# A change to a kernel

A Trainium2 kernel in raw Bass. Each change is traced through the code before it is run; then its result is given, and at the end why.

## The inputs

From the reference program:

~~~python
kernel_name = 'mk_flamingo_gated_d4_seqx_r8_b01a31'
~~~

The reference program's inputs, by name, type and shape:

~~~text
x: float32 [2, 512, 128]
ctx_768: float32 [2, 154, 96]
mask_1x1xSxS2_bk0: bool [1, 1, 512, 154]
g_xattn: float32 [4]
g_ffn: float32 [4]
L0_xattn_Wq: float32 [128, 1024]
L0_xattn_Wk: float32 [96, 1024]
L0_xattn_Wv: float32 [96, 1024]
L0_xattn_Wo: float32 [1024, 128]
L0_xattn_bo: float32 [128]
L0_ffn_weight: float32 [128, 128]
L0_ffn_bias: float32 [128]
L1_xattn_ln_gamma: float32 [128]
L1_xattn_ln_beta: float32 [128]
L1_xattn_Wq: float32 [128, 1024]
L1_xattn_Wkv: float32 [96, 2048]
L1_xattn_Wo: float32 [1024, 128]
L1_xattn_bo: float32 [128]
L1_ffn_sim_matrix: float32 [128, 16]
L1_ffn_gates: float32 [16]
L1_ffn_q_proj: float32 [16, 128, 64]
L1_ffn_k_proj: float32 [16, 128, 64]
L1_ffn_v_proj: float32 [16, 128, 64]
L1_ffn_o_proj: float32 [16, 64, 128]
L2_xattn_Wq: float32 [128, 128]
L2_xattn_Wk: float32 [128, 96]
L2_xattn_Wv: float32 [128, 96]
L2_xattn_Wo: float32 [128, 128]
L2_xattn_bo: float32 [128]
L2_ffn_shared_up: float32 [2, 64, 128]
L2_ffn_shared_down: float32 [2, 128, 64]
L2_ffn_routed_up: float32 [16, 64, 128]
L2_ffn_routed_down: float32 [16, 128, 64]
L2_ffn_router_w: float32 [16, 128]
L3_xattn_w_q: float32 [128, 128]
L3_xattn_b_q: float32 [128]
L3_xattn_w_k: float32 [96, 128]
L3_xattn_b_k: float32 [128]
L3_xattn_w_v: float32 [96, 128]
L3_xattn_b_v: float32 [128]
L3_xattn_w_o: float32 [128, 128]
L3_xattn_b_o: float32 [128]
L3_ffn_W_r: float32 [128, 128]
L3_ffn_W_k: float32 [128, 128]
L3_ffn_W_v: float32 [128, 128]
L3_ffn_mu_r: float32 [128]
L3_ffn_mu_k: float32 [128]
~~~

## The kernel

This version passes the check below. Parts that the changes do not touch are left out, as marked.

~~~python
import numpy as np
import concourse.bass as bass
from concourse import mybir
from concourse.alu_op_type import AluOpType as ALU
F32 = mybir.dt.float32
BF16 = mybir.dt.bfloat16
F16 = mybir.dt.float16
FP8 = mybir.dt.float8e4
U8 = mybir.dt.uint8
ACT = mybir.ActivationFunctionType
AX = mybir.AxisListType
P = 128
B, SEQ, C = 2, 512, 128
TILES = B * SEQ // P
TPB = SEQ // P
KEYS, KPAD = 154, 160
KREM = KPAD - P
CTX = 96
NE = 16
# ... lines 20 to 24 left out
UNITS = [h // 4 for h in HEADS]
UNIT0 = [TILES * sum(UNITS[:l]) for l in range(4)]
# ... lines 27 to 31 left out
    at = 0
# ... lines 33 to 53 left out
def build(nc, x, w128, w96, rows, mask, cf32, cbf, out):
    def sb(name, shape, dt=F32):
        return nc.alloc_sbuf_tensor(name, shape, dt)
# ... lines 57 to 60 left out
    X = sb("X", [P, TILES, C])
# ... lines 62 to 70 left out
    half = sb("half", [P, 1])
    G = [sb(f"G{s}", [P, B, 16, KEYS]) for s in range(2)]
    VOM = [sb(f"VOM{s}", [P, B, 16, C]) for s in range(2)]
    VOR = [sb(f"VOR{s}", [P, B, 4, C]) for s in range(2)]
    WOM = sb("WOM", [P, 5, 4 * C])
    KT = sb("KT", [P, 2, B, KPAD])
    VT = sb("VT", [P, 2, B, KPAD])
# ... lines 78 to 100 left out
    w8T = sb("w8T", [P, C], BF16)
    u16 = sb("u16", [P, 2, C], F16)
    ub = sb("ub", [P, 2, C])
# ... lines 104 to 110 stand in the diff
    T3 = sb("T3", [96, 2, SEQ], BF16)
    t3a = sb("t3a", [NE, SEQ])
    t3b = sb("t3b", [NE, SEQ], BF16)
    q1 = sb("q1", [64, SEQ])
    k1 = sb("k1", [64, SEQ])
    v1 = sb("v1", [P, TPB, 64])
# ... lines 117 to 122 left out
    bank = [psum[:, i, :] for i in range(8)]
    def w(name, n=None, off=0):
        at, size = W128[name]
        at += GROUP_SHIFT[max(i for i in range(4) if at >= GROUP_AT[i])]
        return w128_sb[:, at + off:at + off + (size if n is None else n)]
    def wc(name, n=None, off=0):
        at, size = W96[name]
        return w96_sb[0:CTX, at + off:at + off + (size if n is None else n)]
    at = W96["wk0"][0]
    ys, PC, PCT, ge = (w96_sb[:, at + i * 2 * SEQ:at + (i + 1) * 2 * SEQ].rearrange("p (s n) -> p s n", s=2) for i in range(4))
    def row(name):
        at, size = ROWS[name]
        return rows_sb[:, at:at + size]
    ident = cf_sb[:, 0:P]
# ... lines 137 to 147 left out
    names = ("warm_ready", "setup_pool", "mask_ready", "tgh_ready", "tg_ready", "botg_ready", "w8_step", "w8_ready",
             "kv_psum", "kt_sb", "vt_sb", "g_psum", "g_sb", "vo_psum", "vom_sb", "vor_sb", "wom_sb",
             "stats", "mvs", "ves", "rstds", "lnout", "fstats", "fmvs", "fves", "frstds", "flnout", "f0_upd", "f3_upd", "rwt_sb", "xt_psum", "xt_sb", "q_psum", "q_sb",
# ... lines 151 to 157 stand in the diff
    def ln_index(l, t, second=False):
        return [0, 8, 24, 32][l] + (2 * t + second if l == 1 else t)
    def dve_ln_stats(dve, n, src):
# ... lines 161 to 163 left out
    def pool_ln(pool, n):
        pool.wait_ge(S["mvs"], n + 1)
        pool.tensor_scalar(ve[:, n % 2, :], mv[:, n % 2, 1:2], LN_EPS, 1.0, ALU.add, ALU.mult).then_inc(S["ves"], 1)
        pool.wait_ge(S["ves"], n + 1)
        pool.tensor_tensor(rstd[:, n % 2, :], ve[:, n % 2, :], half[:, :], ALU.pow).then_inc(S["rstds"], 1)
    def dve_ln_apply(dve, n, src, dst):
        dve.wait_ge(S["rstds"], n + 1)
        dve.tensor_scalar(dst, src, mv[:, n % 2, 0:1], rstd[:, n % 2, :], ALU.subtract, ALU.mult).then_inc(S["lnout"], 1)
    def dve_f_stats(dve, l, t):
# ... lines 173 to 177 left out
        dve.bn_stats(st6f[:, n % 2, :], X[:, t, :]).then_inc(S["fstats"], 1)
        dve.wait_ge(S["fstats"], n + 1)
        dve.bn_aggr(mvf[:, n % 2, :], st6f[:, n % 2, :]).then_inc(S["fmvs"], 1)
    def pool_f_ln(pool, l, t):
        n = TILES * l + t
        pool.wait_ge(S["fmvs"], n + 1)
        pool.tensor_scalar(vef[:, n % 2, :], mvf[:, n % 2, 1:2], LN_EPS, 1.0, ALU.add, ALU.mult).then_inc(S["fves"], 1)
        pool.wait_ge(S["fves"], n + 1)
        pool.tensor_tensor(rstdf[:, n % 2, :], vef[:, n % 2, :], half[:, :], ALU.pow).then_inc(S["frstds"], 1)
    def dve_f_apply(dve, l, t):
# ... lines 188 to 194 left out
        dve.tensor_scalar(xf[:, n % 2, :], X[:, t, :], mvf[:, n % 2, 0:1], rstdf[:, n % 2, :], ALU.subtract, ALU.mult).then_inc(S["flnout"], 1)
    bank6_read = [(S["vom_sb"], 16)]
    def bank6(pe, sem_name, count):
        pe.wait_ge(*bank6_read[0])
        bank6_read[0] = (S[sem_name], count)
    KV0 = [0, 8, 16, 17, 18]
    WARM, WARM2 = 12, 2
    warm = sb("warm", [P, 512], BF16)
    HEAD2 = 8
    def pe_pre16(pe):
        def kv(n):
            l, blk = divmod(n, HEAD2)
# ... lines 207 to 214 left out
        for i in range(WARM):
            pe.matmul(bank[7][:, :], warm[:, 0:P], warm[:, :], start=True, stop=True)
        kv(0)
        for i in range(WARM2):
            pe.matmul(bank[7][:, :], warm[:, 0:P], warm[:, :], start=True, stop=True)
        for n in range(2 * HEAD2):
            l, blk = divmod(n, HEAD2)
            if l == 0 and blk % 4 == 0:
                pe.wait_ge(in_w0[blk // 4], 32)
            elif blk == 0:
# ... lines 225 to 228 left out
            for j in range(2):
                r = slice(64 * j, 64 * j + 64)
                mm = pe.matmul(bank[2 + j][:, 0:B * KEYS], w(f"wqT{l}", 128, 128 * blk)[r, :], KT[r, n % 2, :, 0:KEYS],
                               start=True, stop=True)
            mm.then_inc(S["g_psum"], 1)
# ... lines 234 to 245 left out
            for b in range(B):
                for j in range(2):
                    r = slice(64 * j, 64 * j + 64)
                    q = 32 * (2 * (blk % 2) + j)
                    mm = pe.matmul(bank[5 + 2 * j][q:q + 32, b * C:(b + 1) * C], VT[r, n % 2, b, P:KPAD],
                                   w(f"wo{l}", 128, 128 * blk)[r, :], start=True, stop=True)
            mm.then_inc(S["vo_psum"], 1)
# ... lines 253 to 278 left out
    def dve_setup(dve):
        dve.wait_ge(in_mask, 16)
        dve.tensor_scalar(maskb[:, :, :], mask_u8[:, :, :], -LOWEST, LOWEST, ALU.mult, ALU.add).then_inc(S["mask_ready"], 1)
# ... lines 282 to 286 left out
        dve.tensor_scalar(wt[2][:, 0:NE], sg[:, :], 1.0, None, ALU.add).then_inc(S["sg_1"], 1)
# ... lines 288 to 305 left out
        dve.tensor_tensor(w8T[:, :], wt[0][:, :], wt[1][:, :], ALU.add).then_inc(S["w8_ready"], 1)
# ... lines 307 to 335 left out
    def pe_pre1_unit(pe, l, k):
# ... lines 337 to 345 left out
        for j in range(4):
            mm = pe.matmul(bank[3][32 * j:32 * j + 32, 0:C], VT[:, n % 2, b, P:KPAD], WOM[:, WOM0[l] + g, j * C:(j + 1) * C], start=True, stop=True)
        mm.then_inc(S["vo_psum"], 1)
# ... lines 349 to 359 left out
    def pool_pre1_wo(pool):
        pool.wait_ge(in_w[3], 16)
        for l in (2, 3):
            hm = hm2 if l == 2 else hm3
            for g in range(UNITS[l]):
                last = pool.tensor_tensor(WOM[:, WOM0[l] + g, :].rearrange("p (h c) -> p h c", h=4),
# ... lines 366 to 368 left out
    def dve_pre1_kv(dve, l):
# ... lines 370 to 372 left out
        if l == 3:
            dve.tensor_scalar(VT[:, n % 2, :, :], vsrc, w("bv3"), None, ALU.add).then_inc(S["vt_sb"], 1)
        else:
            dve.tensor_copy(VT[:, n % 2, :, :], vsrc).then_inc(S["vt_sb"], 1)
    def pool_pre1_g(pool, l):
# ... lines 378 to 380 left out
        for b in range(B):
            last = pool.tensor_tensor(G[l % 2][:, b, 0:HEADS[l], :],
# ... lines 383 to 393 left out
    def pre1(eng, kind, b, i):
        part, l, k = PRE1[(b, i)]
        if kind == "pe" and i == START:
            eng.wait_ge(S["ys_ready"], (NE + 8) * b + NE)
# ... lines 398 to 411 left out
    def pe_scores(pe, l, t, g):
        u = UNIT0[l] + UNITS[l] * t + g
        a = TILES * l + t
        pe.wait_ge(S["exps"], u + 1)
        if g == 0:
            pe.wait_ge(S["q_sb"] if l >= 2 else S["xt_sb"], (a + 1) if l < 2 else (a - 2 * TILES + 1))
# ... lines 418 to 422 left out
        for i in range(2):
            dst = sview(u)[i][:, 0:2 * KEYS]
            h = 4 * g + 2 * i
            mm = pe.matmul(dst, lhs, G[l % 2][:, t // TPB, h:h + 2, :], start=True, stop=(l != 1))
            if l == 1:
                mm = pe.matmul(dst, identb, maskb[:, t % TPB, :].unsqueeze(1).to_broadcast([P, 2, KEYS]),
                               start=False, stop=True)
        mm.then_inc(S["scores"], 1)
    def dve_max(dve, l, t, g):
        u = UNIT0[l] + UNITS[l] * t + g
        dve.wait_ge(S["scores"], u + 1)
        dve.wait_ge(S["exps"], u + 1)
        last = dve.tensor_reduce((nmr if l == 1 else nm)[:, u % 2, :].rearrange("p (i h) -> p i h", i=2),
                                 psum[:, 2 * (u % 2):2 * (u % 2) + 2, 0:2 * KEYS].rearrange("p i (h k) -> p i h k", h=2), AX.X, ALU.max, negate=True)
        if l == 1:
            last.then_inc(S["rawmax"], 1)
            dve.wait_ge(S["rawmax"], u - UNIT0[1] + 1)
            last = dve.tensor_scalar(nm[:, u % 2, :], nmr[:, u % 2, :], MASKED_ROW, None, ALU.min)
        last.then_inc(S["negmax"], 1)
    def act_exp(act, l, t, g, half):
        u = UNIT0[l] + UNITS[l] * t + g
        if half == 0:
# ... lines 445 to 447 left out
        for j in (2 * half, 2 * half + 1):
            a = act.activation(E[:, u % 2, j, 0:KEYS], sview(u)[j // 2][:, (j % 2) * KEYS:(j % 2 + 1) * KEYS], ACT.Exp,
                               bias=nm[:, u % 2, j:j + 1], accum_out=rs[:, u % 2, j:j + 1])
        if half == 1:
            a.then_inc(S["exps"], 1)
    def dve_norm(dve, l, t, g):
        u = UNIT0[l] + UNITS[l] * t + g
        dve.wait_ge(S["exps"], u + 3)
# ... lines 456 to 458 left out
        r = rr[:, u % 2, :].unsqueeze(2)
        dve.tensor_tensor(NM[:, u % 2, :, :], E[:, u % 2, :, 0:P], r.to_broadcast([P, 4, P]), ALU.mult)
        dve.tensor_tensor(NR[:, u % 2, :, 0:KEYS - P], E[:, u % 2, :, P:KEYS], r.to_broadcast([P, 4, KEYS - P]), ALU.mult).then_inc(S["probs"], 1)
    def pe_turn(pe, l, t, g):
        u = UNIT0[l] + UNITS[l] * t + g
# ... lines 464 to 470 stand in the diff
    def act_pt(act, l, t, g):
        u = UNIT0[l] + UNITS[l] * t + g
        act.wait_ge(S["pt_psum"], u + 3)
        act.wait_ge(S["pv"], u + 1)
        act.activation(PT[:, u % 2, :, :], psum[:, 4:6, :].rearrange("p b q -> p (b q)")[:, 0:5 * P].rearrange("p (j q) -> p j q", j=5), ACT.Copy).then_inc(S["pt_sb"], 1)
    def pe_pv(pe, l, t, g):
        u = UNIT0[l] + UNITS[l] * t + g
# ... lines 478 to 485 left out
        pe.wait_ge(S["pt_sb"], u + 3)
# ... lines 487 to 492 left out
    def pool_xbias(pool, l, t):
# ... lines 494 to 497 left out
        pool.tensor_tensor(X[:, t, :], X[:, t, :], bo_tg[:, l, :], ALU.add).then_inc(S["xbias"], 1)
    def dve_xupd(dve, l, t):
        a = TILES * l + t
        dve.wait_ge(S["pv"], 2 + UNIT0[l] + UNITS[l] * (t + 1))
        dve.wait_ge(S["xbias"], a + 1)
        dve.scalar_tensor_tensor(X[:, t, :], bank[7][:, 0:C], tg[:, l:l + 1], X[:, t, :],
                                 ALU.mult, ALU.add).then_inc(S["xupd"], 1)
# ... lines 505 to 533 left out
    def pe_xT(pe, l, t):
# ... lines 535 to 538 left out
        pe.transpose(bank[6][:, 0:P], xn[:, t % 2, :], ident).then_inc(S["xt_psum"], 1)
    def act_xT(act, l, t):
        a = TILES * l + t
        act.wait_ge(S["xt_psum"], a + 3)
        if l < 2:
            if a >= 2:
                act.wait_ge(S["scores"], UNIT0[l] + UNITS[l] * t - UNITS[l] if t >= 1 else UNIT0[l] - UNITS[l - 1])
        elif a - 2 * TILES >= 2:
            act.wait_ge(S["q_psum"], a - 2 * TILES - 1)
        src = bank[6][:, 0:P]
        if l == 1:
            act.activation(xT[:, t % 2, :], src, ACT.Identity, bias=w("beta"), scale=w("gamma")).then_inc(S["xt_sb"], 1)
# ... lines 551 to 564 stand in the diff
    def act_q(act, l, t):
        if l < 2:
            return
        q = TILES * (l - 2) + t
        act.wait_ge(S["q_psum"], q + 1)
        if q >= 2:
            act.wait_ge(S["scores"], UNIT0[l] + UNITS[l] * (t - 1) if t >= 1 else UNIT0[l] - UNITS[l - 1])
        src = qbank(l, t)
        if l == 3:
            act.activation(qT[:, t % 2, :], src, ACT.Identity, bias=bq_s[:, :], scale=SCALE[l]).then_inc(S["q_sb"], 1)
        else:
            act.activation(qT[:, t % 2, :], src, ACT.Copy, scale=SCALE[l]).then_inc(S["q_sb"], 1)
    bq_s = sb("bq_s", [P, 1])
# ... lines 578 to 591 stand in the diff
                if kind == "act":
                    ((nothing, nothing, nothing, act_xT) if l == 1 else (nothing, nothing, act_xT, act_q))[p](eng, l, tile)
    def attention(layers, eng, kind, first, last):
        us = [(l, t, g) for l in layers for t in range(TILES) for g in range(UNITS[l])]
        n = len(us)
        per = UNITS[layers[0]]
        for i in range(first, n + last):
            if kind != "dve":
                prepare(eng, kind, layers, i)
                for at, l in enumerate(layers):
                    ahead(eng, kind, l, i - at * TILES * per)
                    gate(eng, kind, l, 0, i - at * TILES * per)
# ... lines 604 to 611 stand in the diff
                    pe_f3_v(eng, tile_at(3, i, 7))
                if 3 <= i < n + 3:
                    pe_pv(eng, *us[i - 3])
            if kind == "act":
                if 0 <= i < n:
# ... lines 617 to 624 stand in the diff
                if 4 <= i < n + 4 and us[i - 4][2] == per - 1:
                    dve_xupd(eng, *us[i - 4][0:2])
                prepare(eng, kind, layers, i)
                for at, l in enumerate(layers):
                    ahead(eng, kind, l, i - at * TILES * per)
                if 0 <= i < n:
                    dve_max(eng, *us[i])
                if 1 <= i < n + 1:
                    dve_norm(eng, *us[i - 1])
                for at, l in enumerate(layers):
                    gate(eng, kind, l, 0, i - at * TILES * per)
# ... lines 636 to 645 stand in the diff
        at = GATE[(l, b)]
        m = 2 * (l - 1) + b
        if i == at["norm"] and kind == "pool" and l == 1:
            pool_f1_norm(eng, b)
        if i == at["logits"] and kind == "pe":
            pe_logits(eng, l, b)
        if kind == "dve":
            for part, when in enumerate(at["a"]):
                if i == when and l == 1:
                    dve_gate1a(eng, b, part)
                elif i == when:
                    dve_gate2a(eng, b)
            for part, when in enumerate(at["b"]):
                if i == when and l == 1:
                    dve_gate1b(eng, b)
                elif i == when:
                    dve_gate2b(eng, b, part)
        if i == at["exp"] and kind == "act":
            (act_gate1 if l == 1 else act_gate2)(eng, b)
        if i == at["turn"]:
            if kind == "pe":
                pe_rwT(eng, m)
            if kind == "act":
                act_rwT(eng, m)
            if kind == "pool" and m != 2:
                pool_t3(eng, m)
        if i == at["place"] and kind == "dve":
            (dve_t3 if m == 2 else dve_t3_place)(eng, m)
# ... lines 674 to 676 left out
    def ahead(eng, kind, l, i):
        per = UNITS[l]
        def tile(at):
            return tile_at(l, i, at)
        if kind == "dve" and tile(0) is not None:
            dve_f_stats(eng, l, tile(0))
        if kind == "pool" and tile(0) is not None:
            pool_f_ln(eng, l, tile(0))
        if kind == "dve" and tile(1) is not None:
            dve_f_apply(eng, l, tile(1))
            if l == 0:
                dve_f0_fp8(eng, tile(1))
        turn = tile([5, 3, 2, 2][l])
        if kind == "pe" and turn is not None:
            (pe_f0_turn if l == 0 else pe_y)(eng, l, turn)
        if kind == "act" and turn is not None:
            (act_f0 if l == 0 else act_y)(eng, l, turn)
        if l == 0 and tile(6) is not None:
            if kind == "pe":
                pe_f0(eng, tile(6))
            if kind == "dve":
                dve_f0_out(eng, tile(6))
        if l == 1:
            sim_norm(eng, kind, i)
        if l == 3 and kind == "dve":
            if tile(8) is not None:
                dve_f3_out(eng, tile(8))
            if tile(6) is not None:
                dve_f3_square(eng, tile(6))
            if tile(3) is not None:
                dve_f3_mix(eng, tile(3))
        if l == 3 and kind == "pe" and tile(5) is not None:
            pe_f3_rk(eng, tile(5))
        if l == 3 and kind == "act" and tile(5) is not None:
            act_f3(eng, tile(5))
    def sim_norm(eng, kind, i):
        if kind == "dve" and i == 3:
            eng.wait_ge(in_w[2], 16)
            eng.tensor_tensor(wt[1][:, 0:NE], w("sim"), w("sim"), ALU.mult).then_inc(S["sim_sq"], 1)
            eng.memset(wt[0][:, :], 1.0).then_inc(S["sim_sq"], 1)
        if kind == "pe" and i == 4:
            eng.wait_ge(S["sim_sq"], 2)
            bank6(eng, "sim_ve", 1)
            eng.matmul(bank[6][:, 0:NE], wt[0][:, :], wt[1][:, 0:NE], start=True, stop=True).then_inc(S["sim_psum"], 1)
        if kind == "dve" and i == 4:
            eng.wait_ge(S["sim_psum"], 1)
            eng.memset(wt[3][:, 0:NE], -0.5)
            eng.tensor_scalar(wt[2][:, 0:NE], bank[6][:, 0:NE], 1e-24, None, ALU.max).then_inc(S["sim_ve"], 1)
        if kind == "pool" and i == 4:
            eng.wait_ge(S["sim_ve"], 1)
            eng.tensor_tensor(simN[:, :], wt[2][:, 0:NE], wt[3][:, 0:NE], ALU.pow).then_inc(S["sim_pw"], 1)
        if kind == "dve" and i == 6:
            eng.wait_ge(S["sim_pw"], 1)
            eng.tensor_tensor(simN[:, :], simN[:, :], w("sim"), ALU.mult).then_inc(S["sim_ready"], 1)
    def dve_f0_fp8(dve, t):
        dve.wait_ge(S["flnout"], t + 1)
        dve.tensor_copy(x8[:, t % 2, :], xf[:, t % 2, :], saturate=False).then_inc(S["f8"], 1)
# ... lines 734 to 737 left out
    def dve_f0_out(dve, t):
# ... lines 739 to 741 left out
        dve.tensor_tensor(ub[:, t % 2, :], u16[:, t % 2, :], row("ffn_bias"), ALU.add).then_inc(S["f0_b"], 1)
        dve.wait_ge(S["f0_b"], t + 1)
        dve.scalar_tensor_tensor(X[:, t, :], ub[:, t % 2, :], tg[:, 4:5], X[:, t, :], ALU.mult, ALU.add).then_inc(S["f0_upd"], 1)
# ... lines 745 to 760 left out
    def pe_y(pe, l, t):
# ... lines 762 to 764 left out
        pe.transpose(bank[6][:, 0:P], xf[:, t % 2, :], ident).then_inc(S["y_psum"], 1)
    def act_y(act, l, t):
# ... lines 767 to 769 left out
        act.activation(YT[:, b, 1 + i * P:1 + (i + 1) * P], bank[6][:, 0:P], ACT.Copy).then_inc(S["y_sb"], 1)
# ... lines 771 to 777 left out
    def pe_logits(pe, l, b):
# ... lines 779 to 783 left out
        bank6(pe, "gate", GATE_READ[m])
        for i in range(TPB):
            mm = pe.matmul(bank[6][:, i * NE:(i + 1) * NE], YT[:, b, 1 + i * P:1 + (i + 1) * P], weights, start=True, stop=True)
        mm.then_inc(S["lg_psum"], 1)
    GATE_READ = [1, 14, 28, 34]
    def pe_rwT(pe, m):
# ... lines 790 to 796 stand in the diff
        if m >= 1:
            act.wait_ge(S["t3_ready"], m)
# ... lines 799 to 803 left out
    def pool_t3(pool, m):
# ... lines 805 to 810 left out
        pool.tensor_tensor(t3a[:, :], t3c[:, :], t3h[:, :], ALU.subtract).then_inc(S["t3_pool"], 1)
# ... lines 812 to 814 left out
        pool.tensor_tensor(t3l[:, :], t3a[:, :], t3b[:, :], ALU.subtract).then_inc(S["t3_pool"], 1)
    def dve_t3_place(dve, m):
        dve.wait_ge(S["t3_pool"], 4 * [0, 1, 2, 2][m] + 4)
        if T3_READ[m]:
            dve.wait_ge(S["r_psum"], T3_READ[m])
# ... lines 820 to 822 left out
    def dve_t3(dve, m):
        dve.wait_ge(S["rwt_sb"], m + 1)
        dve.wait_ge(S["r_psum"], T3_READ[m])
# ... lines 826 to 828 left out
        dve.tensor_tensor(t3a[:, :], t3c[:, :], t3b[:, :], ALU.subtract).then_inc(S["t3_step"], 1)
# ... lines 830 to 833 left out
        dve.tensor_tensor(T3[64:64 + NE, m % 2, :], t3a[:, :], t3b[:, :], ALU.subtract).then_inc(S["t3_ready"], 1)
# ... lines 835 to 840 left out
    def gate_links(dve, at):
        step = [at]
        def link(ins):
            step[0] += 1
            ins.then_inc(S["gate"], 1)
            dve.wait_ge(S["gate"], step[0])
        return link
    def dve_gate1a(dve, b, part):
        link = gate_links(dve, 13 * b + (0, 3, 6)[part])
        lg, _, rp, fb, hard = (gt[i][:, :, :] for i in range(5))
        if part == 0:
# ... lines 852 to 857 left out
            link(dve.tensor_scalar(gt[6][:, :, :], lg, 0.0, None, ALU.max))
        if part == 1:
            for i in range(TPB):
                last = dve.max(m8[:, i, :], gt[0][:, i, :])
            link(last)
            link(dve.tensor_copy(mr[:, :, 0:2], m8[:, :, 0:2]))
            for i in range(TPB):
                last = dve.match_replace(gt[2][:, i, :], mr[:, i, :], gt[0][:, i, :], -3e38)
            link(last)
        if part == 2:
            link(dve.tensor_scalar(col[0][:, :, :], m8[:, :, 0:1], 0.0, None, ALU.is_le))
            link(dve.tensor_scalar(fb, rp, -1e38, None, ALU.is_lt))
            link(dve.tensor_tensor(rp, fb, col[0][:, :, :].to_broadcast([P, TPB, NE]), ALU.mult))
            link(dve.tensor_scalar(hard, lg, 0.0, None, ALU.is_gt))
            link(dve.tensor_tensor(fb, rp, hard, ALU.add))
    def dve_gate1b(dve, b):
        link = gate_links(dve, 13 * b + 11)
        ex, fb, wgt = (gt[i][:, :, :] for i in (1, 3, 5))
        dve.wait_ge(S["gate_act"], b + 1)
        link(dve.tensor_tensor(wgt, fb, ex, ALU.mult))
# ... lines 878 to 884 stand in the diff
    R1 = NE + 8
    def rbank(r):
        return bank[2 + r % 2]
    def pe_select(pe, r, sel, t3):
        pe.wait_ge(S["t3_ready"], t3)
        if r >= 2:
# ... lines 891 to 896 stand in the diff
                ahead(eng, kind, 1, 4 * TILES + 4 + e)
# ... lines 898 to 903 stand in the diff
        for e in range(NE):
            if e + 1 < NE:
                pe_select(pe, r0 + e + 1, sel1[:, e + 1, :], b + 1)
            if b == 0:
# ... lines 908 to 920 stand in the diff
            dve.wait_ge(S["r_psum"], r + 1)
            if NE * b + e >= 2:
                dve.wait_ge(S["qkv_psum"], NE * b + e - 1)
            dve.tensor_tensor(ys[:, e % 2, :], YT[:, b, 1:], rbank(r)[:, :], ALU.mult).then_inc(S["ys_ready"], 1)
            if b == 0:
# ... lines 926 to 942 stand in the diff
        pe.matmul(cbank(k)[:, i * P:(i + 1) * P], identb, causal, start=False, stop=True).then_inc(S["cs"], 1)
    def pe_f1_attn(pe, b):
        pre1(pe, "pe", b, START)
        pe_f1_scores(pe, b, 0)
        for i in range(TPB):
# ... lines 948 to 950 left out
            pe.wait_ge(S["cexp"], k + 1)
            if k >= 1:
                pe.wait_ge(S["ct_sb"], k)
            for j in range(i + 1):
                mm = pe.transpose(bank[1][:, j * P:(j + 1) * P], PC[:, k % 2, j * P:(j + 1) * P], ident)
            mm.then_inc(S["ct_psum"], 1)
            pre1(pe, "pe", b, i)
            pe.wait_ge(S["ct_sb"], k + 1)
            if k >= 1:
                pe.wait_ge(S["adup_ready"], k)
            for j in range(i + 1):
                mm = pe.matmul(bank[7][:, 0:64], PCT[:, k % 2, j * P:(j + 1) * P], v1[:, j, :], start=(j == 0), stop=(j == i))
            mm.then_inc(S["ca_psum"], 1)
# ... lines 964 to 967 left out
    def pe_f1_turn(pe, b, i):
        k = TPB * b + i
        pe.wait_ge(S["adup_ready"], k + 1)
        bank6(pe, "at_sb", k + 1)
        pe.transpose(bank[6][:, 0:P], adup[:, :, :], ident).then_inc(S["at_psum"], 1)
    def dve_f1_attn(dve, b):
        def tile_max(i):
            k = TPB * b + i
            dve.wait_ge(S["cs"], k + 1)
            dve.tensor_reduce(col[3][:, i, :], cbank(k)[:, 0:(i + 1) * P], AX.X, ALU.max, negate=True).then_inc(S["cmax"], 1)
        pre1(dve, "dve", b, START)
        tile_max(0)
        for i in range(TPB):
# ... lines 981 to 984 left out
            dve.wait_ge(S["cexp"], k + 1)
            dve.reciprocal(col[2][:, i, :], col[1][:, i, :]).then_inc(S["cr"], 1)
            dve.wait_ge(S["cr"], B + k + 1)
            dve.wait_ge(S["ca_psum"], k + 1)
            if k >= 1:
                dve.wait_ge(S["at_psum"], k)
            dve.tensor_scalar(adup[:, :, :], bank[7][:, 0:64].unsqueeze(1).to_broadcast([P, 2, 64]), col[2][:, i, :], None,
                              ALU.mult).then_inc(S["adup_ready"], 1)
        pre1(dve, "dve", b, END)
    def act_f1_attn(act, b):
        def tile_exp(i):
            k = TPB * b + i
            act.wait_ge(S["cmax"], k + 1)
            if k >= 2:
                act.wait_ge(S["ct_psum"], k - 1)
            act.activation(PC[:, k % 2, 0:(i + 1) * P], cbank(k)[:, 0:(i + 1) * P], ACT.Exp, bias=col[3][:, i, :],
                           accum_out=col[1][:, i, :]).then_inc(S["cexp"], 1)
# ... lines 1002 to 1004 left out
        act.wait_ge(S["qkv_psum"], NE * (b + 1))
        act.activation(q1[:, :], bank[4][0:64, :], ACT.Copy, scale=0.125).then_inc(S["q1_sb"], 1)
        pre1(act, "act", b, START)
        tile_exp(0)
        for i in range(TPB):
# ... lines 1010 to 1012 left out
            act.wait_ge(S["ct_psum"], k + 1)
            if k >= 2:
                act.wait_ge(S["ca_psum"], k - 1)
            act.activation(PCT[:, k % 2, 0:(i + 1) * P], bank[1][:, 0:(i + 1) * P], ACT.Copy).then_inc(S["ct_sb"], 1)
# ... lines 1017 to 1021 left out
    def pe_f1_out(pe, b):
# ... lines 1023 to 1026 left out
        for e in range(8):
            if e + 1 < 8:
                pe_select(pe, r0 + e + 1, sel2[:, e + 1, :], b + 1)
            pe.wait_ge(S["ys_ready"], r0 + e + 1)
            if e == 0 and b >= 1:
                pe.wait_ge(S["xupd"], XDONE["a1"] + b)
            for i in range(TPB):
                mm = pe.matmul(bank[5][:, i * C:(i + 1) * C], ys[:, e % 2, i * P:(i + 1) * P], w("o", 128, 128 * e),
                               start=(e == 0 and i == 0), stop=(e == 7), skip_group_check=True)
            mm.then_inc(S["o_psum"], 1)
    def dve_f1_out(dve, b):
        for e in range(8):
            r = R1 * b + NE + e
            dve.wait_ge(S["r_psum"], r + 1)
            if e == 0:
                dve.wait_ge(S["at_sb"], TPB * (b + 1))
# ... lines 1043 to 1048 stand in the diff
        dve.scalar_tensor_tensor(X[:, TPB * b:TPB * (b + 1), :], bank[src][:, :].rearrange("p (t c) -> p t c", t=TPB),
                                 tg[:, gate:gate + 1], X[:, TPB * b:TPB * (b + 1), :], ALU.mult, ALU.add).then_inc(S["xupd"], 1)
    def dve_gate2a(dve, b):
# ... lines 1052 to 1055 left out
        link(dve.tensor_reduce(col[0][:, :, 0], lgp, AX.X, ALU.max))
        link(dve.tensor_tensor(gt[0][:, :, :], lgp, col[0][:, :, :].to_broadcast([P, TPB, NE]), ALU.subtract))
    def dve_gate2b(dve, b, part):
        m = 2 + b
        link = gate_links(dve, 26 + 6 * b + (2, 4)[part])
        if part == 0:
            dve.wait_ge(S["gate_act"], m + 1)
            link(dve.tensor_reduce(col[1][:, :, 0], gt[1][:, :, :], AX.X, ALU.add))
            dve.reciprocal(col[2][:, :, :], col[1][:, :, :]).then_inc(S["cr"], 1)
            dve.wait_ge(S["cr"], 10 + b + 1)
            link(dve.tensor_tensor(gt[2][:, :, :], gt[1][:, :, :], col[2][:, :, :].to_broadcast([P, TPB, NE]), ALU.mult))
        if part == 1:
            for i in range(TPB):
                last = dve.max(m8[:, i, :], gt[2][:, i, :])
            link(last)
            link(dve.tensor_copy(mr[:, :, 0:4], m8[:, :, 0:4]))
            for i in range(TPB):
# ... lines 1073 to 1084 stand in the diff
            if n >= 2:
                pe.wait_ge(S["gelu_ready"], n - 1)
            pe.matmul(bank[n % 2][:, :], w("up", 128, 128 * k), YT[:, b, 1:], start=True, stop=True).then_inc(S["up_psum"], 1)
        def down(k):
            n = NUP * b + k
            if k == 0:
                pe.wait_ge(S["gelu_ready"], n + 1)
                if b >= 1:
                    pe.wait_ge(S["xupd"], XDONE["a2"] + b)
                src = ge[:, n % 2, :]
            else:
                pe.wait_ge(S["ys_ready"], R2 + 8 * b + k)
                src = ys[:, (8 * b + k - 1) % 2, :]
            for i in range(TPB):
                mm = pe.matmul(bank[5][:, i * C:(i + 1) * C], src[:, i * P:(i + 1) * P], w("down", 128, 128 * k),
# ... lines 1100 to 1112 stand in the diff
            act.wait_ge(S["up_psum"], n + 1)
            if n >= 2:
                p = n - 2
                if p % NUP == 0:
                    act.wait_ge(S["o_psum"], 16 + p + 1)
                else:
# ... lines 1119 to 1126 stand in the diff
            dve.wait_ge(S["gelu_ready"], NUP * b + k + 1)
            q = 8 * b + k - 1
            if q >= 2:
                dve.wait_ge(S["o_psum"], 16 + NUP * ((q - 2) // 8) + (q - 2) % 8 + 2)
# ... lines 1131 to 1136 stand in the diff
    def dve_f3_mix(dve, t):
        b, i = divmod(t, TPB)
        dve.wait_ge(S["y_sb"], 2 * TILES + t + 1)
        if t >= 2:
            dve.wait_ge(S["f3_rk"], t - 1)
        before, now = YT[:, b, i * P:(i + 1) * P], YT[:, b, 1 + i * P:1 + (i + 1) * P]
        dve.tensor_scalar(PC[:, t % 2, 0:C], before, omr[:, 0:1], None, ALU.mult)
        dve.tensor_scalar(PC[:, t % 2, C:2 * C], before, omr[:, 1:2], None, ALU.mult).then_inc(S["f3_a"], 1)
        dve.wait_ge(S["f3_a"], t + 1)
        dve.scalar_tensor_tensor(ys[:, t % 2, 0:C], now, w("muR"), PC[:, t % 2, 0:C], ALU.mult, ALU.add)
        dve.scalar_tensor_tensor(ys[:, t % 2, C:2 * C], now, w("muK"), PC[:, t % 2, C:2 * C], ALU.mult, ALU.add).then_inc(S["f3_b"], 1)
# ... lines 1148 to 1164 left out
    def pe_f3_v(pe, t):
# ... lines 1166 to 1170 left out
        pe.matmul(bank[7][:, C:2 * C], ge[:, t % 2, C:2 * C], w("wv"), start=(t + 2 >= TILES), stop=True,
                  skip_group_check=True).then_inc(S["f3_v"], 1)
    def dve_f3_out(dve, t):
        dve.wait_ge(S["f3_v"], t + 1)
        dve.scalar_tensor_tensor(PCT[:, t % 2, C:2 * C], PCT[:, t % 2, 0:C], 1.0, bank[7][:, C:2 * C], ALU.add, ALU.mult).then_inc(S["f3_u"], 1)
        dve.wait_ge(S["f3_u"], t + 1)
        dve.scalar_tensor_tensor(X[:, t, :], PCT[:, t % 2, C:2 * C], tgh[:, :], X[:, t, :], ALU.mult, ALU.add).then_inc(S["f3_upd"], 1)
    with nc.Block() as block:
        @block.sync
        def _(sp):
# ... lines 1181 to 1198 left out
            sp.dma_start(X[:, :, :], x.rearrange("b (t p) c -> p (b t) c", p=P)).then_inc(in_x, 16)
# ... lines 1200 to 1205 left out
            for upto in (TPB, TILES - 1, TILES):
                sp.wait_ge(S["f3_upd"], upto)
                sp.dma_start(out.rearrange("b (t p) c -> p (b t) c", p=P)[:, done:upto, :], X[:, done:upto, :]).then_inc(out_done, 16)
# ... lines 1209 to 1211 left out
        def _(pool):
            pool.memset(half[:, :], -0.5)
# ... lines 1214 to 1216 left out
            pool.memset(YT[:, :, 0:1], 0.0)
            pool.memset(mr[:, :, :], 3e38).then_inc(S["setup_pool"], 1)
            pool.wait_ge(S["setup_pool"], 1)
            attention([0, 1], pool, "pool", -4, 4)
# ... lines 1221 to 1230 stand in the diff
            act.dma_start(cf_sb[:, :], cf32).then_inc(in_c, 16)
            act.dma_start(mask_u8[:, :, :], mask.rearrange("(t p) k -> p t k", p=P)).then_inc(in_mask, 16)
            act.sem_inc(S["exps"], 2)
            act.sem_inc(S["pt_sb"], 2)
            act_pre16(act)
            act.wait_ge(S["setup_pool"], 1)
            attention([0, 1], act, "act", -4, 4)
# ... lines 1238 to 1248 stand in the diff
            dve.sem_inc(S["xupd"], 2)
            dve_pre16(dve)
            dve.wait_ge(S["setup_pool"], 1)
            attention([0, 1], dve, "dve", -2, 4)
            for b in range(B):
                dve_f1_ys(dve, b)
                if b == 0:
                    dve.wait_ge(in_w[3], 16)
                    dve.tensor_scalar(omr[:, 0:1], w("muR"), -1.0, 1.0, ALU.mult, ALU.add)
                    dve.tensor_scalar(omr[:, 1:2], w("muK"), -1.0, 1.0, ALU.mult, ALU.add)
                    dve.tensor_scalar(bq_s[:, :], w("bq3"), SCALE[3], None, ALU.mult)
# ... lines 1260 to 1269 stand in the diff
            pe.sem_inc(S["pv"], 2)
            pe.sem_inc(S["xt_psum"], 2)
            pe_pre16(pe)
            pe.wait_ge(in_c, 32)
            attention([0, 1], pe, "pe", -4, 4)
            for b in range(B):
# ... lines 1276 to 1285 stand in the diff
    up = np.concatenate([f("L2_ffn_shared_up"), f("L2_ffn_routed_up")]).reshape(18 * 64, C)
    down = np.concatenate([f("L2_ffn_shared_down"), f("L2_ffn_routed_down")]).transpose(0, 2, 1).reshape(18 * 64, C)
    colv = lambda k: f(k).reshape(P, 1)
    parts = {
# ... lines 1290 to 1293 left out
        "qk": np.concatenate([f("L1_ffn_q_proj"), f("L1_ffn_k_proj")], 2).transpose(1, 0, 2).reshape(C, -1),
# ... lines 1295 to 1300 left out
        "router": f("L2_ffn_router_w").T, "up": up.T,
        "down": down.reshape(9, 128, C).transpose(1, 0, 2).reshape(128, -1),
# ... lines 1303 to 1327 left out
    at = 2 * P + NE * P
# ... lines 1329 to 1342 left out
~~~

## The check

Each version is built for the chip and then run in the instruction-level simulator with its race detector on. The run must end, and the outputs must be finite and agree with the reference within bounds. A version can fail by a data race, a semaphore race, a deadlock, NaN or inf, wrong values, a read of memory that it has not written, or a refusal by the build. The simulator fills memory that was never written with NaN and refuses most reads of bytes that still belong to an earlier tile.

## Change 1, to the kernel above

~~~diff
--- before.py
+++ after.py
@@ -104,7 +104,8 @@
     YT = sb("YT", [P, B, 1 + SEQ])
     simN = sb("simN", [P, NE])
     sg = sb("sg", [P, NE])
-    gt = [sb(f"gt{i}", [P, TPB, NE]) for i in range(8)]
+    gt = [sb(f"gt{i}", [P, TPB, NE]) for i in range(7)]
+    RW = [sb(f"RW{i}", [P, TPB, NE]) for i in range(2)]
     m8 = sb("m8", [P, TPB, 8])
     mr = sb("mr", [P, TPB, 8])
     col = [sb(f"col{i}", [P, TPB, 1]) for i in range(4)]
@@ -151,7 +152,7 @@
              "scores", "rawmax", "negmax", "exps", "recips", "probs", "pt_psum", "pt_sb", "pv", "xbias", "xupd",
              "f8", "f8b", "f8t_psum", "f8t_sb", "f0_psum", "f0_16", "f0_b",
              "y_psum", "y_sb", "sq", "sqs", "rns", "lg_psum", "gate", "gate_act", "rw_ready", "rwt_psum", "t3_step", "t3_pool", "t3_ready",
-             "r_psum", "ys_ready", "qkv_psum", "qkv_sb", "q1_sb", "k1_sb", "cs", "cmax", "cexp", "cnorm", "ct_psum", "ct_sb", "ca_psum", "cr", "adup_ready",
+             "r_psum", "ys_ready", "qkv_psum", "v_psum", "v_mul", "v_sb", "q1_sb", "k1_sb", "cs", "cmax", "cexp", "cnorm", "ct_psum", "ct_sb", "ca_psum", "cr", "adup_ready",
              "at_psum", "at_sb", "o_psum", "sim_sq", "sim_psum", "sim_ve", "sim_pw", "sim_ready", "sg_e", "sg_1", "sg_ready",
              "up_psum", "gelu_ready", "f3_a", "f3_b", "f3_rk", "f3_th", "f3_relu", "f3_k2", "f3_v", "f3_u")
     S = {n: sem(n) for n in names}
@@ -464,7 +465,7 @@
         pe.wait_ge(S["probs"], u + 1)
         pe.wait_ge(S["pt_sb"], u + 2)
         if l == 2:
-            pe.wait_ge(S["q_sb"], min(t + 3, TILES))
+            pe.wait_ge(S["q_sb"], min(t + 4, TILES))
         for j in range(4):
             pe.transpose(bank[4][:, j * P:(j + 1) * P], NM[:, u % 2, j, :], ident)
         pe.transpose(bank[5][:, 0:P], NR[:, u % 2, :, :], ident).then_inc(S["pt_psum"], 1)
@@ -551,14 +552,14 @@
         else:
             act.activation(xT[:, t % 2, :], src, ACT.Copy).then_inc(S["xt_sb"], 1)
     def qbank(l, t):
-        return bank[5][:, P:2 * P] if l == 2 and t >= 1 else bank[6][:, 0:P]
+        return bank[5][:, P:2 * P] if l == 2 and t >= 2 else bank[6][:, 0:P]
     def pe_q(pe, l, t):
         if l < 2:
             return
         pe.wait_ge(S["xt_sb"], TILES * l + t + 1)
-        if l == 2 and t >= 1:
+        if l == 2 and t >= 2:
             pe.wait_ge(S["q_sb"], t)
-            pe.wait_ge(S["pt_sb"], UNIT0[2] + 2 + max(t - 3, 0))
+            pe.wait_ge(S["pt_sb"], UNIT0[2] + 2 + max(t - 4, 0))
         else:
             bank6(pe, "q_sb", TILES * (l - 2) + t + 1)
         pe.matmul(qbank(l, t), w(f"wq{l}"), xT[:, t % 2, :], start=True, stop=True).then_inc(S["q_psum"], 1)
@@ -578,14 +579,14 @@
     def prepare(eng, kind, layers, i):
         per = UNITS[layers[0]]
         for p in ([i % 4] if per == 4 else (3, 2, 1, 0)):
-            at, tile = divmod(i // 4 + 1 if per == 4 else i + 4 - p, TILES)
+            at, tile = divmod(i // 4 + 1 if per == 4 else i + 5 - p, TILES)
             if 0 <= at < len(layers):
                 l = layers[at]
                 if kind == "dve":
                     (dve_a_stats, dve_a_apply, dve_a_apply2, nothing)[p](eng, l, tile)
                 if kind == "pool" and p == 0:
                     pool_a(eng, l, tile)
-                if l == 2 and p == 3 and tile >= 1:
+                if l == 2 and p == 3 and tile >= 2:
                     continue
                 if kind == "pe":
                     ((nothing, nothing, nothing, pe_xT) if l == 1 else (nothing, nothing, pe_xT, pe_q))[p](eng, l, tile)
@@ -604,8 +605,8 @@
             if kind == "pe":
                 if 0 <= i < n:
                     pe_scores(eng, *us[i])
-                if layers == [2] and 1 <= i + 1 < TILES:
-                    pe_q(eng, 2, i + 1)
+                if layers == [2] and 2 <= i + 2 < TILES:
+                    pe_q(eng, 2, i + 2)
                 if 2 <= i < n + 2:
                     pe_turn(eng, *us[i - 2])
                 if 3 in layers and tile_at(3, i, 7) is not None:
@@ -617,8 +618,8 @@
                     act_exp(eng, *us[i], half=0)
                 if 2 <= i < n + 2:
                     act_pt(eng, *us[i - 2])
-                if layers == [2] and 1 <= i + 1 < TILES:
-                    act_q(eng, 2, i + 1)
+                if layers == [2] and 2 <= i + 2 < TILES:
+                    act_q(eng, 2, i + 2)
                 if 0 <= i < n:
                     act_exp(eng, *us[i], half=1)
             if kind == "dve":
@@ -636,10 +637,10 @@
     def nothing(eng, l, t):
         pass
     GATE = {1: (24, 26, 28), 2: (10, 11, 12)}
-    GATE = {(1, 0): dict(norm=22, logits=24, a=(24, 25, 26), exp=26, b=(28,), turn=30, place=33),
+    GATE = {(1, 0): dict(norm=22, logits=24, a=(24, 25, 26), exp=26, b=(28,), turn=31, place=34),
             (1, 1): dict(norm=0, logits=4, a=(4, 5, 6), exp=7, b=(9,), turn=11, place=15),
             (2, 0): dict(norm=0, logits=11, a=(11,), exp=12, b=(12, 12), turn=13, place=13),
-            (2, 1): dict(norm=0, logits=0, a=(0,), exp=1, b=(2, 3), turn=5, place=7)}
+            (2, 1): dict(norm=0, logits=1, a=(1,), exp=2, b=(3, 5), turn=6, place=8)}
     def gate(eng, kind, l, b, i):
         if (l, b) not in GATE:
             return
@@ -790,7 +791,7 @@
         pe.wait_ge(S["rw_ready"], m + 1)
         bank6(pe, "rwt_sb", m + 1)
         for i in range(TPB):
-            mm = pe.transpose(bank[6][0:NE, i * P:(i + 1) * P], gt[7][:, i, :], ident)
+            mm = pe.transpose(bank[6][0:NE, i * P:(i + 1) * P], RW[m % 2][:, i, :], ident)
         mm.then_inc(S["rwt_psum"], 1)
     def act_rwT(act, m):
         act.wait_ge(S["rwt_psum"], m + 1)
@@ -878,7 +879,7 @@
         link(dve.tensor_reduce(col[1][:, :, 0], wgt, AX.X, ALU.add))
         dve.reciprocal(col[2][:, :, :], col[1][:, :, :]).then_inc(S["cr"], 1)
         dve.wait_ge(S["cr"], b + 1)
-        dve.tensor_tensor(gt[7][:, :, :], wgt, col[2][:, :, :].to_broadcast([P, TPB, NE]), ALU.mult).then_inc(S["rw_ready"], 1)
+        dve.tensor_tensor(RW[b][:, :, :], wgt, col[2][:, :, :].to_broadcast([P, TPB, NE]), ALU.mult).then_inc(S["rw_ready"], 1)
     def act_gate1(act, b):
         act.wait_ge(S["gate"], 13 * b + 3)
         act.activation(gt[1][:, :, :], gt[6][:, :, :], ACT.Exp).then_inc(S["gate_act"], 1)
@@ -891,6 +892,12 @@
             pe.wait_ge(S["ys_ready"], r - 1)
         pe.matmul(rbank(r)[:, :], sel, T3[:, (t3 - 1) % 2, :], start=True, stop=True).then_inc(S["r_psum"], 1)
     A1_REST = 3
+    def first2(eng, kind, b, e):
+        if b == 1 and e in (5, 7, 9, 11):
+            prepare(eng, kind, [2], (e - 5) // 2 - 5)
+    def first3(eng, kind, b, k):
+        if b == 1 and k in (2, 4, 6, 7):
+            prepare(eng, kind, [3], (2, 4, 6, 7).index(k) - 4)
     def rest1(eng, kind):
         for e in range(NE):
             if e < A1_REST:
@@ -898,6 +905,31 @@
             gate(eng, kind, 1, 1, e)
             if kind == "pool" and e == A1_REST:
                 pool_pre1_wo(eng)
+    V_STEPS = (0, 1, 1, 2, 3)
+    def pe_f1_v(pe, b, i, half):
+        k = TPB * b + i
+        if k == 0:
+            pe.wait_ge(S["exps"], 2 + UNIT0[2])
+        elif i == 0:
+            pe.wait_ge(S["ct_sb"], TPB * b)
+            pe.wait_ge(S["cexp"], TPB * b)
+        if k:
+            pe.wait_ge(S["v_mul"], 2 * k - 1 + half)
+        pe.matmul(bank[half][:, :], YT[:, b, 1 + i * P:1 + (i + 1) * P], w("v", 512, 512 * half), start=True, stop=True).then_inc(S["v_psum"], 1)
+    def dve_f1_v(dve, b, i, part):
+        k = TPB * b + i
+        by_expert = PC.rearrange("p s n -> p (s n)").rearrange("p (e d) -> p e d", e=NE)
+        if part < 2:
+            dve.wait_ge(S["v_psum"], 2 * k + part + 1)
+            if b and i == 0:
+                dve.wait_ge(S["ct_psum"], TPB * b)
+                dve.wait_ge(S["ca_psum"], TPB * b)
+            experts = slice(8 * part, 8 * part + 8)
+            dve.tensor_tensor(by_expert[:, experts, :], bank[part].rearrange("p (e d) -> p e d", e=8),
+                              RW[b][:, i, experts].unsqueeze(2).to_broadcast([P, 8, 64]), ALU.mult).then_inc(S["v_mul"], 1)
+        else:
+            dve.wait_ge(S["v_mul"], 2 * k + 2)
+            dve.tensor_reduce(v1[:, i, :], by_expert.rearrange("p e d -> p d e"), AX.X, ALU.add).then_inc(S["v_sb"], 1)
     def pe_f1_qkv(pe, b):
         r0 = R1 * b
         pe_select(pe, r0, sel1[:, 0, :], b + 1)
@@ -908,13 +940,13 @@
                 if e < A1_REST:
                     ahead(pe, "pe", 1, 4 * TILES + 4 + e)
                 gate(pe, "pe", 1, 1, e)
+            first2(pe, "pe", b, e)
             pe.wait_ge(S["ys_ready"], r0 + e + 1)
             y = ys[:, e % 2, :]
-            pe.matmul(bank[4][:, :], w("qk", 128, 128 * e), y, start=(e == 0), stop=(e == NE - 1))
-            for i in range(TPB):
-                mm = pe.matmul(bank[5][:, i * 64:(i + 1) * 64], y[:, i * P:(i + 1) * P], w("v", 64, 64 * e),
-                               start=(e == 0 and i == 0), stop=(e == NE - 1), skip_group_check=True)
-            mm.then_inc(S["qkv_psum"], 1)
+            pe.matmul(bank[4][:, :], w("qk", 128, 128 * e), y, start=(e == 0), stop=(e == NE - 1)).then_inc(S["qkv_psum"], 1)
+            for half in range(2):
+                if e % TPB == V_STEPS[half]:
+                    pe_f1_v(pe, b, e // TPB, half)
     def dve_f1_ys(dve, b):
         for e in range(NE):
             r = R1 * b + e
@@ -926,17 +958,26 @@
                 if e < A1_REST:
                     ahead(dve, "dve", 1, 4 * TILES + 4 + e)
                 gate(dve, "dve", 1, 1, e)
+            first2(dve, "dve", b, e)
+            if b == 1 and e == 0:
+                dve_f1_done(dve, 0)
+            for part in range(3):
+                i, r = divmod(e - V_STEPS[2 + part], TPB)
+                if r == 0 and i >= 0:
+                    dve_f1_v(dve, b, i, part)
+        for part in range(3):
+            if V_STEPS[2 + part] >= TPB:
+                dve_f1_v(dve, b, TPB - 1, part)
         dve.wait_ge(S["qkv_psum"], NE * (b + 1))
         dve.wait_ge(S["q1_sb"], b + 1)
         dve.tensor_copy(k1[:, :], bank[4][64:128, :]).then_inc(S["k1_sb"], 1)
-        dve.tensor_copy(v1[:, :, :], bank[5][:, 0:TPB * 64].rearrange("p (t d) -> p t d", t=TPB)).then_inc(S["qkv_sb"], 1)
     def cbank(k):
         return bank[4 * (k % 2)]
     def pe_f1_scores(pe, b, i):
         k = TPB * b + i
         pe.wait_ge(S["k1_sb"], b + 1)
         if i == 1:
-            pe.wait_ge(S["qkv_sb"], b + 1)
+            pe.wait_ge(S["v_sb"], TPB * (b + 1))
         if k >= 2:
             pe.wait_ge(S["cexp"], k - 1)
         pe.matmul(cbank(k)[:, 0:(i + 1) * P], q1[:, i * P:(i + 1) * P], k1[:, 0:(i + 1) * P], start=True, stop=False)
@@ -1043,6 +1084,9 @@
             if e >= 2:
                 dve.wait_ge(S["o_psum"], 8 * b + e - 1)
             dve.tensor_tensor(ys[:, e % 2, :], aT[:, :], rbank(r)[:, :], ALU.mult).then_inc(S["ys_ready"], 1)
+        if b == 1:
+            dve_f1_done(dve, 1)
+    def dve_f1_done(dve, b):
         dve.wait_ge(S["o_psum"], 8 * (b + 1))
         dve_xupd_batch(dve, b, 5)
     def dve_xupd_batch(dve, b, gate, src=5):
@@ -1073,12 +1117,16 @@
                 last = dve.match_replace(gt[3][:, i, :], mr[:, i, :], gt[2][:, i, :], 0.0)
             last.then_inc(S["cnorm"], 1)
             dve.wait_ge(S["cnorm"], b + 1)
-            dve.tensor_tensor(gt[7][:, :, :], gt[2][:, :, :], gt[3][:, :, :], ALU.subtract).then_inc(S["rw_ready"], 1)
+            dve.tensor_tensor(RW[b][:, :, :], gt[2][:, :, :], gt[3][:, :, :], ALU.subtract).then_inc(S["rw_ready"], 1)
     def act_gate2(act, b):
         act.wait_ge(S["gate"], 26 + 6 * b + 2)
         act.activation(gt[1][:, :, :], gt[0][:, :, :], ACT.Exp).then_inc(S["gate_act"], 1)
     R2 = 2 * R1
     NUP = 9
+    def rest2(eng, kind):
+        for i in (TILES + 5, TILES + 6):
+            ahead(eng, kind, 2, i)
+            gate(eng, kind, 2, 0, i)
     def pe_f2(pe, b):
         def up(k):
             n = NUP * b + k
@@ -1100,13 +1148,21 @@
                                start=(k == 0 and i == 0), stop=(k == NUP - 1), skip_group_check=True)
             mm.then_inc(S["o_psum"], 1)
         up(0)
+        if b == 0:
+            up(1)
+            rest2(pe, "pe")
         for k in range(NUP):
             if k + 1 < NUP:
-                up(k + 1)
+                if b or k:
+                    up(k + 1)
+                if k == 0:
+                    down(0)
                 pe_select(pe, R2 + 8 * b + k, sel2[:, k, :], 2 + b + 1)
-            down(k)
+            if k:
+                down(k)
             if b == 0:
                 gate(pe, "pe", 2, 1, k)
+            first3(pe, "pe", b, k)
     def act_f2(act, b):
         for k in range(NUP):
             n = NUP * b + k
@@ -1119,8 +1175,13 @@
                     act.wait_ge(S["ys_ready"], R2 + 8 * (p // NUP) + p % NUP)
             act.activation(ge[:, n % 2, :], bank[n % 2][:, :], ACT.Gelu).then_inc(S["gelu_ready"], 1)
             if b == 0:
+                if k == 0:
+                    rest2(act, "act")
                 gate(act, "act", 2, 1, k)
+            first3(act, "act", b, k)
     def dve_f2(dve, b):
+        if b == 0:
+            rest2(dve, "dve")
         for k in range(1, NUP):
             r = R2 + 8 * b + k - 1
             dve.wait_ge(S["r_psum"], r + 1)
@@ -1131,6 +1192,7 @@
             dve.tensor_tensor(ys[:, q % 2, :], ge[:, (NUP * b + k) % 2, :], rbank(r)[:, :], ALU.mult).then_inc(S["ys_ready"], 1)
             if b == 0:
                 gate(dve, "dve", 2, 1, k - 1)
+            first3(dve, "dve", b, k - 1)
         dve.wait_ge(S["o_psum"], 16 + NUP * (b + 1))
         dve_xupd_batch(dve, b, 6)
     omr = sb("omr", [P, 2])
@@ -1221,10 +1283,15 @@
             rest1(pool, "pool")
             pool_pre1_g(pool, 2)
             pool_pre1_g(pool, 3)
-            attention([2], pool, "pool", -4, 7)
+            for e in range(NE):
+                first2(pool, "pool", 1, e)
+            attention([2], pool, "pool", -1, 5)
+            rest2(pool, "pool")
             for k in range(NUP):
                 gate(pool, "pool", 2, 1, k)
-            attention([3], pool, "pool", -4, 12)
+            for k in range(NUP):
+                first3(pool, "pool", 1, k)
+            attention([3], pool, "pool", 0, 12)
         @block.scalar
         def _(act):
             act.dma_start(rows_sb[:, :], rows.to_broadcast([P, NROWS])).then_inc(in_rows, 16)
@@ -1238,11 +1305,13 @@
             for b in range(B):
                 if b == 0:
                     rest1(act, "act")
+                for e in range(NE):
+                    first2(act, "act", b, e)
                 act_f1_attn(act, b)
-            attention([2], act, "act", -4, 7)
+            attention([2], act, "act", -1, 5)
             for b in range(B):
                 act_f2(act, b)
-            attention([3], act, "act", -4, 12)
+            attention([3], act, "act", 0, 12)
         @block.vector
         def _(dve):
             dve.memset(warm[:, :], 0.0).then_inc(S["warm_ready"], 1)
@@ -1260,10 +1329,10 @@
                 dve_f1_attn(dve, b)
                 dve_f1_out(dve, b)
             dve.memset(mr[:, :, :], -1.0)
-            attention([2], dve, "dve", -4, 7)
+            attention([2], dve, "dve", -1, 5)
             for b in range(B):
                 dve_f2(dve, b)
-            attention([3], dve, "dve", -4, 12)
+            attention([3], dve, "dve", 0, 12)
         @block.tensor
         def _(pe):
             pe.sem_inc(S["pt_psum"], 2)
@@ -1276,10 +1345,10 @@
                 pe_f1_qkv(pe, b)
                 pe_f1_attn(pe, b)
                 pe_f1_out(pe, b)
-            attention([2], pe, "pe", -4, 7)
+            attention([2], pe, "pe", -1, 5)
             for b in range(B):
                 pe_f2(pe, b)
-            attention([3], pe, "pe", -4, 12)
+            attention([3], pe, "pe", 0, 12)
 def layout(i):
     f = lambda k: np.asarray(i[k])
     w64 = lambda a: a.reshape(8, 128, a.shape[1]).transpose(1, 0, 2).reshape(128, -1)
~~~

### Trace

1. The diff, hunk by hunk.
- `gt` shrinks from 8 to 7 tiles; `RW[0..1]` ([P, TPB, NE]) are new.
- Semaphores: `qkv_sb` goes; `v_psum`, `v_mul`, `v_sb` come.
- `pe_turn`, `qbank`, `pe_q`, `prepare`, `attention`: layer 2's query runs one step earlier; bank 5 columns 128:256 from t=2, bank 6 for t=0 and 1.
- `GATE`: (1,0) turn/place become 31/34; (2,1) becomes logits 1, a (1,), exp 2, b (3,5), turn 6, place 8.
- `pe_rwT`, `dve_gate1b`, `dve_gate2b`: `gt[7]` becomes `RW`.
- `first2`, `first3`: parts of `prepare` move into f1 and f2 loops.
- `pe_f1_v`, `dve_f1_v`: v through banks 0 and 1 and `PC`.
- `pe_f1_qkv`, `dve_f1_ys`: the old v accumulation in bank 5 goes; `dve_f1_done(0)` moves to b=1, e=0.
- `rest2`: iterations 13 and 14 of layer 2's `ahead` and `gate` move into f2.
- `pe_f2`, `act_f2`, `dve_f2`: order of `up(1)`, `down(0)`, `rest2`, `first3`.
- The four engine bodies: new `attention` bounds (-1,5) and (0,12).

2. RW. `RW[b]` is written by `dve_gate1b` and `dve_gate2b`, and read by `pe_rwT` as `RW[m % 2]`. For m = 0..3 that is 0,1,0,1, the b of each gate. Both writers increment `rw_ready`, and PE waits `S["rw_ready"], m + 1`. `dve_f1_v` also reads `RW[b]`, on the writing engine. Its `v_psum` increment comes from PE after `pe_select` has waited on `t3_ready`, downstream of `rw_ready`. This closes.

3. New v. The old weights were 16 slices of 64 columns; the new ones are `w("v", 512, 512 * half)`, the same 1024 columns. An output of 512 fp32 fills one bank, the limit the Trainium skill's PSUM page gives.
`V_STEPS = (0, 1, 1, 2, 3)`: PE runs half 0 at e=0,4,8,12 and half 1 at e=1,5,9,13. DVE runs part 0 at e=1,5,9,13, part 1 at 2,6,10,14 and part 2 at 3,7,11,15, so the tail loop adds nothing.
Reuse: for k=1, half 0 waits `v_mul >= 1` (bank 0 read), half 1 waits `v_mul >= 2`. For k=7 they wait 13 and 14, the right values. `by_expert` is 2*512 = 1024 = 16*64 columns of `PC`.
For b=1, DVE waits `ct_psum >= 4` and `ca_psum >= 4`, so the readers of `PC` and `v1` are done. For bank 0 at k=0, `exps >= 2 + UNIT0[2]` covers every earlier score. This closes.

4. Bank 5 and the delayed update. Could PE's `pe_q(2, 2)` overwrite bank 5 while `dve_f1_done(1)` reads it? `pe_q(2, 2)` runs at i=0. Before it, in the same iteration, `prepare` runs p=2: i+5-2 = 3, so `pe_xT(2, 3)`, which reads `xn` of tile 3. DVE applies tile 3 at i=-1 (i+5-1 = 3), after `dve_f1_done(1)` on its own queue, which the Trainium skill's PSUM page calls strict FIFO. The wait lines of `pe_xT` are left out, but it cannot pass without tile 3's `lnout`. The o accumulation for b=1 waits `xupd >= XDONE["a1"] + 1`, given by `dve_f1_done(0)` at e=0. This closes on the printed lines.

5. Bank 5 in layer 2. At iteration i, PE writes q(i+2) after waiting `q_sb >= i+2` and `pt_sb >= UNIT0[2] + 2 + max(i-2, 0)`. That second value is the count after `act_pt(i-3)`. `pe_turn(i-2)` waits `q_sb >= i+2`, so q(0..i+1) have been read. ACT reads q(i+2) after `act_pt(i-2)`, and the next turn waits i+3. This closes with no cycle.

6. `first2` at e = 5, 7, 9, 11 calls i = -5..-2. The newest stats are tile 3 at i=-2, all of batch 0, updated at e=0. Tile 4 starts at i=-1, after `dve_f1_done(1)`. Pool reaches `first2` after `pool_pre1_g(3)`; the `PRE1` table is left out, so which visit supplies its input is not visible.

7. `rest2` covers i = 13 and 14; attention([2]) now ends at i = 8+5-1 = 12. On PE: `up(0)`, `up(1)`, `rest2`, `down(0)`, `pe_select(R2, ..., 3)`. ACT does gelu 0, then `rest2`, then gelu 1. DVE does `rest2` first, including `dve_t3(2)` at i=13. PE's k=0 select needs `t3_ready >= 3`, given by that call. ACT's k=2 needs `o_psum >= 17`, from `down(0)`, issued before the select. This closes.

8. Gate (2,1), one engine at a time. PE calls `gate(pe, "pe", 2, 1, k)` for k = 0..8. ACT also passes k = 0..8, and Pool loops `range(NUP)`, 0..8. DVE calls `gate(dve, "dve", 2, 1, k - 1)` inside `for k in range(1, NUP)`. With `NUP = 9`, k runs 1..8 and the index runs 0..7.
The new points: a=1 is met at k=2, b=3 at k=4, b=5 at k=6. Turn 6 belongs to PE, ACT and Pool and is met. `place=8` is tested by `if i == at["place"] and kind == "dve"`, and DVE's index never reaches 8. The former value was 7, met at k=8.

9. Is (2,1) placed anywhere else? `attention` passes b=0 in its printed `gate` calls, `rest2` passes (2, 0), and `rest1` passes (1, 1). `dve_f2` is printed whole across its hunks, and after its loop it only waits on `o_psum` and calls `dve_xupd_batch`. `first3` calls only `prepare`. So `dve_t3_place(dve, 3)` is never emitted.

10. Consequence. In `pe_f2(1)` the select is `pe_select(pe, R2 + 8 * b + k, sel2[:, k, :], 2 + b + 1)`, that is t3 = 4, and it opens with `pe.wait_ge(S["t3_ready"], t3)`. The gates publish one T3 each: m=0 and 1 by `dve_t3_place`, m=2 by `dve_t3`, matching waits of 1, 2, 3. The fourth is m=3 and has no issuer. `t3_ready` stays at 3.
PE stops at b=1, k=0, after `down(0)`. DVE in `dve_f2(1)` waits at k=1 for `r_psum >= R2 + 9`, which PE never issues. ACT stops on later `up_psum` counts, and the output DMA waits on `f3_upd`. The increment line inside `dve_t3_place` is left out, but a function that is not called increments nothing.

11. Remaining place: `first3` uses i = -4..-1 at k indices 2, 4, 6, 7; DVE's 0..7 reaches all four, so only `place` falls off the end.

12. Ranking. The new v path and the bank 5 reuse close at steps 3 to 5. The missing T3 placement for batch 1 of layer 2's FFN holds on every schedule: PE waits for ever on `t3_ready >= 4`. The forecast is a hang.

Verdict before the run: it deadlocks (chance of passing: 4 in 100).

### Result

The version deadlocked.

~~~text
DeadlockException: Deadlock detected!
simulate(): machine quiescent with 17 timeline(s) still parked — deadlock:
  core 0 I-1579: parked on SemWait { wait: SyncWait { sync_type: semaphore, id: 208, ant_name: Some("up_psum"), wait_mode: sem_ge_imm, wait_value: Some(12), wait_reg: None }, receive_overhead_ns: 4 }
  core 0 I-3854: parked on SemWait { wait: SyncWait { sync_type: semaphore, id: 180, ant_name: Some("r_psum"), wait_mode: sem_ge_imm, wait_value: Some(57), wait_reg: None }, receive_overhead_ns: 11 }
  core 0 I-411: parked on SemWait { wait: SyncWait { sync_type: semaphore, id: 133, ant_name: Some("mvs"), wait_mode: sem_ge_imm, wait_value: Some(33), wait_reg: None }, receive_overhead_ns: 35 }
[cut]
~~~

## Trying a fix

Steps 8 to 10 found it. The parked `r_psum` wait for 57 is R2 + 8 + 1 in `dve_f2(1)`, and `up_psum` 12 is ACT's n = 11. `mvs` 33 is Pool's layer 3 tile 0. All follow PE stopping at `t3_ready` 4, because `place=8` exceeds DVE's last index 7.

~~~diff
--- before.py
+++ after.py
@@ -641,5 +641,5 @@
             (1, 1): dict(norm=0, logits=4, a=(4, 5, 6), exp=7, b=(9,), turn=11, place=15),
             (2, 0): dict(norm=0, logits=11, a=(11,), exp=12, b=(12, 12), turn=13, place=13),
-            (2, 1): dict(norm=0, logits=1, a=(1,), exp=2, b=(3, 5), turn=6, place=8)}
+            (2, 1): dict(norm=0, logits=1, a=(1,), exp=2, b=(3, 5), turn=6, place=7)}
     def gate(eng, kind, l, b, i):
         if (l, b) not in GATE:
~~~

Index 7 is DVE's last pass, at k=8, so `dve_t3_place(dve, 3)` is issued before `dve_f2(1)`. Its input comes from turn 6, which needs only `rw_ready` from DVE index 5 and no later DVE work, so no cycle forms. The PE select for b=1 can then pass. What remains is code the hang hid: `first3` inside f2 and `attention([3])` starting at 0, whose printed orders agree between engines but whose helpers are partly left out. Chance of passing: 85 in 100.

The patched version passed the check.

The run confirms that `place=7` lets the kernel end with right values; the patched version was not run on a chip. It cures the fault; the only waits that come with it are those inside the restored `dve_t3_place` call. Only the later `place` is given up. By the printed code, a `gate` call with index 8 after the loop of `dve_f2`, for `b == 0` alone, should serve too; it was not run. The forecast's "needs only `rw_ready`" is false: `bank6` and `act.wait_ge(S["t3_ready"], m)` also gate turn 6, though neither needs later DVE work.

## Why change 1 failed

The rule comes from the code: a gate point acts only if its engine calls `gate` with that index. Before the change, `place=7` was DVE's last index, so the table and the loop bound agreed with nothing to spare. A chip would hang too: the Trainium skill's page on debugging hangs names unsatisfiable semaphore waits as a cause.

The trace in hindsight. The forecast of a hang was right. Step 8 decided it, and steps 9 and 10 carried it to `t3_ready`; these three hold. The result bears out step 10's parked waits of DVE and ACT. Pool's wait on `mvs` was not predicted. Steps 4 and 6 rested in part on left-out lines, `pe_xT`'s waits and the `PRE1` table, and step 10 on the increment inside `dve_t3_place`. The patched version keeps the v path, `RW`, the bank 5 timing, `rest2` and `first3` as the change wrote them, and it passed, so no second fault lay behind the hang under this check.

To carry over. When a schedule table moves an action to a new index, check for each engine that performs the action that its own `gate` calls reach that index, because here DVE's calls ended at 7 while PE, ACT and Pool went to 8.
